# Tidying of the schedule constants and planner, a per-tile load of the first input chunk, and a two-part store of the last output chunk

A Trainium2 kernel in raw Bass, reviewed for correctness before it was run.

## The reference

~~~python
import numpy as np
import jax
import jax.numpy as jnp
def _softmax(x, axis=-1):
    return jax.nn.softmax(x, axis=axis)
def _gelu(x):
    return jax.nn.gelu(x, approximate=True)
def _silu(x):
    return jax.nn.silu(x)
def _sigmoid(x):
    return jax.nn.sigmoid(x)
def _layernorm(x, axis=-1, eps=1e-05):
    m = jnp.mean(x, axis=axis, keepdims=True)
    v = jnp.var(x, axis=axis, keepdims=True)
    return (x - m) / jnp.sqrt(v + eps)
def _scatter_add(tgt, idx, src, axis=0):
    return tgt.at[idx].add(src)
def _segment_sum(src, seg, n):
    return jax.ops.segment_sum(src, seg, n)
kernel_name = 'mk_macaron_d1_jaxref_r8_21c69f'
def setup_inputs(seed: int=0):
    np.random.seed(seed)
    _w = jnp.asarray
    def _L0_attn_setup():
        import jax, jax.numpy as jnp
        import numpy as np
        HIDDEN = 256
        HEADS = 16
        HEAD_DIM = HIDDEN // HEADS
        key = jax.random.key(seed)
        kx, kq, kk, kv, ko = jax.random.split(key, 5)
        s = 1.0 / np.sqrt(HIDDEN)
        return {'x': jax.random.normal(kx, (2, 256, HIDDEN), dtype=jnp.float32), 'Wq': jax.random.normal(kq, (HIDDEN, HIDDEN), dtype=jnp.float32) * s, 'Wk': jax.random.normal(kk, (HIDDEN, HIDDEN), dtype=jnp.float32) * s, 'Wv': jax.random.normal(kv, (HIDDEN, HIDDEN), dtype=jnp.float32) * s, 'Wo': jax.random.normal(ko, (HIDDEN, HIDDEN), dtype=jnp.float32) * s}
    _L0_attn_in = _L0_attn_setup()
    def _L0_ffn_setup():
        import jax, jax.numpy as jnp
        import numpy as np
        HID = 256
        INTER = 1024
        NEXP = 8
        TOPK = 2
        EPS = 1e-05
        def _mock_fused_moe(x, selected_experts, routing_weights, expert_weight):
            y = jnp.einsum('bsh,hd->bsd', x, expert_weight)
            scale = routing_weights.sum(axis=-1, keepdims=True)
            return y * scale
        key = jax.random.key(seed)
        ks = jax.random.split(key, 6)
        s = lambda fan_in: 1.0 / np.sqrt(fan_in)
        return {'hidden_states': jax.random.normal(ks[0], (4, 512, HID), dtype=jnp.float32), 'gate_w': jax.random.uniform(ks[1], (HID, NEXP), jnp.float32, -s(HID), s(HID)), 'up_w': jax.random.uniform(ks[2], (HID, INTER), jnp.float32, -s(HID), s(HID)), 'down_w': jax.random.uniform(ks[3], (INTER, HID), jnp.float32, -s(INTER), s(INTER)), 'expert_weight': jax.random.normal(ks[4], (HID, HID), dtype=jnp.float32), 'ln_gamma': jnp.ones((HID,), jnp.float32), 'ln_beta': jnp.zeros((HID,), jnp.float32)}
    _L0_ffn_in = _L0_ffn_setup()
    _d = {'L0_attn_x': _L0_attn_in['x'], 'L0_attn_Wq': _L0_attn_in['Wq'], 'L0_attn_Wk': _L0_attn_in['Wk'], 'L0_attn_Wv': _L0_attn_in['Wv'], 'L0_attn_Wo': _L0_attn_in['Wo'], 'L0_ffn_gate_w': _L0_ffn_in['gate_w'], 'L0_ffn_up_w': _L0_ffn_in['up_w'], 'L0_ffn_down_w': _L0_ffn_in['down_w'], 'L0_ffn_expert_weight': _L0_ffn_in['expert_weight'], 'L0_ffn_ln_gamma': _L0_ffn_in['ln_gamma'], 'L0_ffn_ln_beta': _L0_ffn_in['ln_beta']}
    _x0 = _d['L0_attn_x']
    _d['L0_attn_x'] = jax.random.normal(jax.random.fold_in(jax.random.key(seed), 1), (1, 2048, 256), dtype=_x0.dtype)
    del _x0
    return _d
def reference(L0_attn_x, L0_attn_Wq, L0_attn_Wk, L0_attn_Wv, L0_attn_Wo, L0_ffn_gate_w, L0_ffn_up_w, L0_ffn_down_w, L0_ffn_expert_weight, L0_ffn_ln_gamma, L0_ffn_ln_beta):
    def _L0_attn_ref(x, Wq, Wk, Wv, Wo):
        import jax, jax.numpy as jnp
        import numpy as np
        HIDDEN = 256
        HEADS = 16
        HEAD_DIM = HIDDEN // HEADS
        b, s, _ = x.shape
        def split_heads(t):
            return t.reshape(b, s, HEADS, HEAD_DIM).transpose(0, 2, 1, 3)
        Q = split_heads(x @ Wq.T)
        K = split_heads(x @ Wk.T)
        V = split_heads(x @ Wv.T)
        scores = jnp.einsum('bhqd,bhkd->bhqk', Q, K) / jnp.sqrt(jnp.float32(HEAD_DIM))
        causal = jnp.tril(jnp.ones((s, s), dtype=bool))
        scores = jnp.where(causal, scores, jnp.float32(-jnp.inf))
        attn = jax.nn.softmax(scores, axis=-1)
        out = jnp.einsum('bhqk,bhkd->bhqd', attn, V)
        out = out.transpose(0, 2, 1, 3).reshape(b, s, HIDDEN)
        return out @ Wo.T
    def _L0_ffn_ref(hidden_states, gate_w, up_w, down_w, expert_weight, ln_gamma, ln_beta):
        import jax, jax.numpy as jnp
        import numpy as np
        HID = 256
        INTER = 1024
        NEXP = 8
        TOPK = 2
        EPS = 1e-05
        def _mock_fused_moe(x, selected_experts, routing_weights, expert_weight):
            y = jnp.einsum('bsh,hd->bsd', x, expert_weight)
            scale = routing_weights.sum(axis=-1, keepdims=True)
            return y * scale
        residuals = hidden_states
        logits = jnp.einsum('bsh,he->bse', hidden_states, gate_w)
        routing_weights, selected_experts = jax.lax.top_k(logits, TOPK)
        h = jnp.einsum('bsh,hi->bsi', residuals, up_w)
        h = jnp.square(jax.nn.relu(h))
        shared_out = jnp.einsum('bsi,ih->bsh', h, down_w)
        moe_out = _mock_fused_moe(hidden_states, selected_experts, routing_weights, expert_weight)
        y = shared_out + moe_out
        mu = y.mean(axis=-1, keepdims=True)
        var = jnp.mean(jnp.square(y - mu), axis=-1, keepdims=True)
        return (y - mu) * jax.lax.rsqrt(var + EPS) * ln_gamma + ln_beta
    x = L0_attn_x
    x = x + 0.5 * _L0_ffn_ref(_layernorm(x, axis=-1), L0_ffn_gate_w, L0_ffn_up_w, L0_ffn_down_w, L0_ffn_expert_weight, L0_ffn_ln_gamma, L0_ffn_ln_beta)
    x = x + _L0_attn_ref(_layernorm(x, axis=-1), L0_attn_Wq, L0_attn_Wk, L0_attn_Wv, L0_attn_Wo)
    x = x + 0.5 * _L0_ffn_ref(_layernorm(x, axis=-1), L0_ffn_gate_w, L0_ffn_up_w, L0_ffn_down_w, L0_ffn_expert_weight, L0_ffn_ln_gamma, L0_ffn_ln_beta)
    return x
_drawn_inputs = setup_inputs
def setup_inputs(seed=0):
    import zlib
    import numpy as np
    out = dict(_drawn_inputs(seed))
    spreads = {'L0_ffn_ln_gamma': (1.0, 0.2), 'L0_ffn_ln_beta': (0.0, 0.1)}
    factors = {}
    for name, (base, spread) in spreads.items():
        noise = np.random.default_rng([zlib.crc32(name.encode()), seed]).standard_normal(out[name].shape)
        drawn = base * np.exp(spread * noise) if base else spread * noise
        out[name] = jnp.asarray(drawn.astype(out[name].dtype))
    for name, factor in factors.items():
        out[name] = (out[name] * factor).astype(out[name].dtype)
    return out
~~~

## The kernel before

This version passed the check below.

Parts that the change does not touch are left out, as marked.

~~~python
from contextlib import ExitStack
import concourse.bass as bass
from concourse import mybir
F32 = mybir.dt.float32
F32R = mybir.dt.float32r
BF16 = mybir.dt.bfloat16
ALU = mybir.AluOpType
ACT = mybir.ActivationFunctionType
AX = mybir.AxisListType
P = 128
S = 2048
D = 256
I = 1024
E = 8
H = 16
DH = D // H
KC = D // P
IC = I // P
CH = 512
NC = S // CH
TC = CH // P
NT = S // P
IH = I // 2
G = 4
NG = H // G
YW = D + E
PARTS = 6 * DH
NSH = 3
EPS = 1e-5
LOWEST = -3.0e38
SCALE = float(DH) ** -0.5
KB = 1024
PJ = (2, 3, 6, 7)
STACK0 = 1
IN_C2 = 1
TURN_W = 2
SEL_AT = 1
TURNING = 2
SENDING = 7
PROJ_AT = 7
PROJ_PER = 1
DIAG_COST = 300
PRO = 16
NB = 4
UNITS = [(c, g) for c in range(NC) for g in range(NG)]
NU = len(UNITS)
STEPS = [(u, kt) for u, (c, g) in enumerate(UNITS) for kt in range(TC * c + TC)]
FIRST = [sum(TC * c + TC for c, _ in UNITS[:u]) for u in range(NU + 1)]
PIECES = [(u, i, ch, pair) for u, (c, g) in enumerate(UNITS) for i in range(TC) for ch in range(c + 1) for pair in range(2)]
NR = 2
WARM = 32
TURN_X = 1
LAG = 2
LEAD = 5
STATS_AT = 2
TURN_AFTER = 1
LAST_PROJ = 2
def attention_plan():
    plan, done = [], [0]
    later, turning, sending = {}, {}, {}
    def width(s):
        u, kt = STEPS[s]
        return CH - max(0, P * (kt - TC * UNITS[u][0]))
    step_cost = [G * (2 * width(s) + 60) for s in range(len(STEPS))]
    piece_cost = []
    for u, i, ch, pair in PIECES:
        piece_cost.append(2 * CH + 60 if ch < UNITS[u][0] else 2 * P * (i + 1) + DIAG_COST)
    def at(step, *event):
        later.setdefault(step, []).append(event)
    def turns():
        for w in list(turning):
            turning[w] -= 1
            if turning[w] <= 0 or done[0] == len(PIECES):
                plan.append(("turn", w))
                del turning[w]
                sending[w] = SENDING
    def piece():
        u = PIECES[done[0]][0]
        plan.append(("max", done[0]))
        done[0] += 1
        turns()
        if done[0] == len(PIECES) or PIECES[done[0]][0] != u:
            plan.append(("top", u))
            turning[u] = TURNING
    def tick(force=False):
        if done[0] == len(PIECES):
            turns()
        for w in list(sending):
            sending[w] -= 1
            if not sending[w] or force:
                plan.append(("rows", w))
                del sending[w]
    for u, (c, g) in enumerate(UNITS):
        at(FIRST[u + 1] + LAG + 2, "inv", u)
        if g % 2:
            at(FIRST[u + 1] + LAG + 5, "norm", u)
        if g == NG - 1 and c < NC - 1:
            for k in range(TC):
                at(FIRST[u + 1] + LAG + PROJ_AT + k // PROJ_PER, "proj", (c, k))
    while done[0] < PRO:
        piece()
    tick(True)
    for s, (u, kt) in enumerate(STEPS):
        start, end = FIRST[u], FIRST[u + 1]
        if kt == 0:
            goal = min(len(PIECES), 2 * (FIRST[min(u + 2, NU)] + LEAD)) if u + 1 < NU else len(PIECES)
            ahead = sum(piece_cost[done[0]:goal])
            total = sum(step_cost[start:end - (LEAD if u == NU - 2 else 0)])
            spent = 0
            given = 0
        for j in range(G):
            plan.append(("exp", (s, j)))
            tick()
            if j == 2 and s >= LAG:
                plan.append(("pv", s - LAG))
                if STEPS[s - LAG + 1][0] != STEPS[s - LAG][0]:
                    acc = STEPS[s - LAG][0]
            spent += step_cost[s] / G
            if j == 3 and s >= LAG and STEPS[s - LAG + 1][0] != STEPS[s - LAG][0]:
                plan.append(("acc", STEPS[s - LAG][0]))
            while done[0] < goal and given + piece_cost[done[0]] / 2 <= ahead * spent / total:
                given += piece_cost[done[0]]
                piece()
        if s == end - 1:
            while done[0] < goal:
                piece()
        plan.extend(later.pop(s, []))
        if s == FIRST[NU - 2]:
            plan.append(("norm_x", None))
    for s in range(len(STEPS) - LAG, len(STEPS)):
        if s == len(STEPS) - TURN_X:
            plan.append(("turn_x", None))
        plan.append(("pv", s))
    plan.append(("acc", NU - 1))
    for s in sorted(later):
        plan.extend(later[s])
    return plan
PLAN = attention_plan()
def slots_of(plan):
    uses = [e for e in plan if e[0] in ("max", "turn", "proj")]
    return {e: z for z, e in enumerate(uses)}
SLOT = slots_of(PLAN)
PROJECTED = [SLOT[("proj", (c, TC - 1))] + 1 for c in range(NC - 1)]
SLOTS = len(SLOT)
EARLY = IN_C2 + 2 * TC
EARLY_EVENTS = [[]]
for n_events, planned in enumerate(PLAN):
    EARLY_EVENTS[-1].append(planned)
    if planned in SLOT:
        if len(EARLY_EVENTS) == EARLY:
            break
        EARLY_EVENTS.append([])
MAIN = n_events + 1
def bank_of(z):
    return 0 if z < EARLY else 4 + 2 * (z % 2)
LAST_PIECE = [max(n for n, p in enumerate(PIECES) if p[0] == u) for u in range(NU)]
def build(nc, x_in, wqT, wkT, wvT, woT, gate_w, up_w, down_w, expert_w, gamma, beta, out):
    def at(name, kb, shape, dt):
        return nc.alloc_sbuf_tensor_at(name, shape, dt, offset=16512 + int(kb * KB))
    with ExitStack() as ctx:
        def sem(name):
            return ctx.enter_context(nc.semaphore(name))
# ... lines 163 to 168 left out
        def tiny(name, shape, dt=F32):
# ... lines 170 to 174 left out
            small += -(-size // 32) * 32
            return t
        eps_t = tiny("eps_t", [P, 1])
        stat = tiny("stat", [P, TC, 6])
# ... lines 179 to 189 left out
        WU, WD, WG = KC * I, IC * D, KC * YW
        wall = at("wall", 8, [P, 2 * (WU + WD + WG)], F32R)
        wu = [wall[:, k * WU:(k + 1) * WU].rearrange("p (c n) -> p c n", c=KC) for k in range(2)]
        o = 2 * WU
        wd = [wall[:, o + k * WD:o + (k + 1) * WD].rearrange("p (c n) -> p c n", c=IC) for k in range(2)]
        o += 2 * WD
        wg = [wall[:, o + k * WG:o + (k + 1) * WG].rearrange("p (c n) -> p c n", c=KC) for k in range(2)]
        x = at("x", 52.125, [P, NT, D], F32)
        xn = at("xn", 44.125, [P, 2, TC, D], F32)
        xT = [[at(f"xT{b}{k}", 68.5 + 8 * b + 4 * k, [P, KC, CH], F32R) for k in range(2)] for b in range(2)]
        hT = [at(f"hT{k}", 85 + 16 * k, [P, IC, CH], F32R) for k in range(2)]
        relu = at("relu", 117, [P, NR, CH], F32)
        sq = at("sq", 121, [P, 2, CH], F32)
        moe = at("moe", 125, [P, 2, D], F32)
        y = at("y", 127, [P, 2, D], F32)
        yh = at("yh", 129, [P, 2, D], F32)
        raw_u = at("raw_u", 133, [P, KC, I], F32)
        raw_d = at("raw_d", 141, [P, IC, D], F32)
        raw_g = at("raw_g", 149, [P, KC, YW], F32)
        wp = [[at(f"wp{m}{k}", 154 + 4 * m + 2 * k, [P, KC, D], F32R) for k in range(2)] for m in range(3)]
        xqT = [[at(f"xqT{b}{k}", 178 + 8 * b + 4 * k, [P, KC, CH], F32R) for k in range(2)] for b in range(2)]
        parts = at("parts", 166, [P, NB, 3, CH], BF16)
        rest = at("rest", 194, [P, 2, CH], F32)
        NRE = 2
        Q = at("Q", 8.125, [P, NC, H, CH], BF16)
        K = at("K", 72.125, [P, H, S], BF16)
        V = at("V", 136.125, [P, NT, H, DH + 1], F32)
        pr = at("pr", 154, [P, 3, G, CH], F32)
        sums = at("sums", 178, [P, 2, CH], F32)
        att = at("att", 182, [P, KC, CH], F32)
        rb = at("rb", 186, [P, 2, CH], F32)
        x1t = at("x1t", 190, [P, TC, D], F32)
        mrow = at("mrow", 194, [G * TC, 2, NSH, P], BF16)
        mrest = at("mrest", 195.5, [G * TC, 2, P], F32)
        den = at("den", 196.5, [P, 2, G * CH // P], F32)
        inv = at("inv", 197, [P, 2, G * CH // P], F32)
        raw_w = at("raw_w", 198, [P, 3, KC, D], F32)
        mxp = at("mxp", 204, [P, 3, NC + 1, G, TC], F32)
        neg = at("neg", 206.5, [G * TC, 2, P], F32)
        mcol = at("mcol", 205, [P, 2, G * TC], F32)
        ones = at("ones", 205.25, [NSH, CH], BF16)
        ps = ctx.enter_context(nc.psum_tensor("ps", [P, 8, CH], F32))
        wall_d = nc.dram_tensor("wall_d", (P, 2 * (WU + WD + WG)), F32).ap()
        x1_d = nc.dram_tensor("x1_d", (S, D), F32).ap()
        x2_d = nc.dram_tensor("x2_d", (S, D), F32).ap()
        part_d = nc.dram_tensor("part_d", (2, 3, D, S), BF16).ap()
        sums_d = nc.dram_tensor("sums_d", (NU, G, 32, CH), F32).ap()
        inv_d = nc.dram_tensor("inv_d", (NU, G * CH), F32).ap()
        def rows(ap, c):
            return ap[c * CH:(c + 1) * CH, :].rearrange("(t p) d -> p t d", p=P)
        x_loaded = [[sem(f"x_loaded{f}{c}") for c in range(NC)] for f in range(2)]
        wu_loaded, wv_loaded, wd_loaded, wg_loaded, wp_loaded, wo_loaded, gb_loaded = (sem(n) for n in ("wu_loaded", "wv_loaded", "wd_loaded", "wg_loaded", "wp_loaded", "wo_loaded", "gb_loaded"))
        consts_ready = sem("consts_ready")
        w_hi, w_lo = sem("w_hi"), sem("w_lo")
        wall_stored, wall_back = sem("wall_stored"), sem("wall_back")
        gb_ready = sem("gb_ready")
        eps_ready = sem("eps_ready")
        act_own = sem("act_own")
        dve = sem("dve")
        pool = sem("pool")
        stats_done, mv_ready, sd_ready, xn_ready = sem("stats_done"), sem("mv_ready"), sem("sd_ready"), sem("xn_ready")
        turned, xT_hi, xT_lo = sem("turned"), sem("xT_hi"), sem("xT_lo")
        up_done, relu_done, sq_done, hi_done, lo_done = (sem(n) for n in ("up_done", "relu_done", "sq_done", "hi_done", "lo_done"))
        moe_done, y_done = sem("moe_done"), sem("y_done")
        route_ready, moe_scaled, y_summed = sem("route_ready"), sem("moe_scaled"), sem("y_summed")
        mv2_ready, sd2_ready, yh_ready, x_beta, x_done = (sem(n) for n in ("mv2_ready", "sd2_ready", "yh_ready", "x_beta", "x_done"))
        x1_stored = [sem(f"x1_stored{c}") for c in range(NC)]
        x2_stored = [sem(f"x2_stored{c}") for c in range(NC)]
        out_stored = sem("out_stored")
        pj_done, part_h, rest_done, part_m, part_l = (sem(n) for n in ("pj_done", "part_h", "rest_done", "part_m", "part_l"))
        vj_done, v_done, v_ones = sem("vj_done"), sem("v_done"), sem("v_ones")
        parts_stored = [sem(f"parts_stored{k}") for k in range(NB)]
        qk_loaded = [sem(f"qk_loaded{c}") for c in range(NC)]
        ones_ready, ones_loaded = sem("ones_ready"), sem("ones_loaded")
        at_start = sem("at_start")
        slot_full, slot_free = sem("slot_full"), sem("slot_free")
        top_ready, mrow_ready = sem("top_ready"), sem("mrow_ready")
        m_loaded = [sem(f"m_loaded{k}") for k in range(2)]
        qk_done, exp_done, sel_done, pv_done, acc_out = (sem(n) for n in ("qk_done", "exp_done", "sel_done", "pv_done", "acc_out"))
        sums_stored, den_loaded, inv_ready, inv_stored, norm_done = (sem(n) for n in ("sums_stored", "den_loaded", "inv_ready", "inv_stored", "norm_done"))
        att_loaded = [sem(f"att_loaded{k}") for k in range(NG)]
        rb_loaded = [sem(f"rb_loaded{k}") for k in range(NG)]
        x1t_loaded = sem("x1t_loaded")
        NF = NC
        FT = NC * TC
        def turn_no(phase, c):
            return phase * NC + c
        def diag_before(s):
            return sum(1 for u, kt in STEPS[:s] if kt >= TC * UNITS[u][0])
        DIAG = [diag_before(s) for s in range(len(STEPS) + 1)]
        block = ctx.enter_context(nc.Block())
        @block.sync
        def _(sp):
            sp.dma_start(x[:, 0:TC, :], rows(x_in, 0)).then_inc(x_loaded[0][0], 16)
            for k, loaded in enumerate((wu_loaded, wv_loaded)):
                sp.dma_start(raw_u[:, :, k * IH:(k + 1) * IH], up_w.rearrange("(c p) n -> p c n", p=P)[:, :, k * IH:(k + 1) * IH]).then_inc(loaded, 16)
            sp.dma_start(raw_g[:, :, 0:D], expert_w.rearrange("(c p) n -> p c n", p=P)).then_inc(wg_loaded, 16)
            sp.dma_start(raw_g[:, :, D:YW], gate_w.rearrange("(c p) n -> p c n", p=P)).then_inc(wg_loaded, 16)
            sp.dma_start(raw_d[:], down_w.rearrange("(c p) n -> p c n", p=P)).then_inc(wd_loaded, 16)
            sp.dma_start(x[:, TC:2 * TC, :], rows(x_in, 1)).then_inc(x_loaded[0][1], 16)
            sp.dma_start(gam[:], gamma.rearrange("(a d) -> a d", a=1).broadcast_to([P, D])).then_inc(gb_loaded, 16)
            sp.dma_start(bet[:], beta.rearrange("(a d) -> a d", a=1).broadcast_to([P, D])).then_inc(gb_loaded, 16)
            for c in range(2, NC):
                sp.dma_start(x[:, TC * c:TC * c + TC, :], rows(x_in, c)).then_inc(x_loaded[0][c], 16)
            for m, w in enumerate((wqT, wkT, wvT)):
                sp.dma_start(raw_w[:, m], w.rearrange("(c p) n -> p c n", p=P)).then_inc(wp_loaded, 16)
            sp.dma_start(wo[:], woT.rearrange("(c p) n -> p c n", p=P)).then_inc(wo_loaded, 16)
            sp.wait_ge(w_hi, 4)
            sp.wait_ge(w_lo, 4)
            sp.dma_start(wall_d, wall[:].bitcast(F32)).then_inc(wall_stored, 16)
            for c in range(NC):
                sp.wait_ge(x_done, TC * (c + 1))
                sp.dma_start(rows(x1_d, c), x[:, TC * c:TC * c + TC, :]).then_inc(x1_stored[c], 16)
            sp.wait_ge(wall_stored, 16)
            sp.wait_ge(y_summed, FT)
            for c in range(NC):
                sp.wait_ge(x1_stored[c], 16)
            sp.wait_ge(ones_ready, 1)
            sp.dma_start(K[PARTS:PARTS + NSH].rearrange("r h (a s) -> r (h a) s", s=CH), ones[:].rearrange("r (a s) -> r a s", a=1).broadcast_to([NSH, H * NC, CH])).then_inc(ones_loaded, 16)
            def stack(c):
                for k in range(NB):
                    sp.wait_ge(parts_stored[k], 16 * (c + 1))
                if c == 2:
                    sp.wait_ge(turned, 2 * NC)
                for m, dst in ((0, Q[:, c]), (1, K[:, :, c * CH:(c + 1) * CH])):
                    row = 0
                    for part in range(3):
                        src = part_d[m, :, :, c * CH:(c + 1) * CH]
                        if m == 0:
                            src = src[part:part + 1].broadcast_to([3 - part, D, CH])
                        else:
                            src = src[0:3 - part].rearrange("a (d h) s -> (a d) h s", d=DH)
                        sp.dma_start(dst[row:row + (3 - part) * DH], src).then_inc(qk_loaded[c], 16)
                        row += (3 - part) * DH
            for c in range(NC):
                for w in range(4):
# ... lines 326 to 328 left out
                    sp.dma_start(part_d[m, :, hc * P:(hc + 1) * P, c * CH:(c + 1) * CH].rearrange("a d s -> d a s"),
                                 parts[:, n % NB]).then_inc(parts_stored[n % NB], 16)
                if c == STACK0:
                    stack(0)
            stack(1)
            for k in range(2):
                sp.wait_ge(m_loaded[k], 16 * NSH)
                stack(2 + k)
            for u, (c, g) in enumerate(UNITS):
                if u == 0:
                    sp.wait_ge(vj_done, NT)
                    sp.dma_start(x1t[:], rows(x1_d, 0)).then_inc(x1t_loaded, 16)
                sp.wait_ge(acc_out, u + 1)
                sp.dma_start(sums_d[u].rearrange("j r q -> (j r) q"), sums[:, u % 2]).then_inc(sums_stored, 16)
# ... lines 343 to 349 left out
                if u == NU - 1:
                    sp.wait_ge(qk_done, G * len(STEPS))
                    for k in (1, 2):
                        sp.wait_ge(x2_stored[k], 16)
                        sp.dma_start(x[:, TC * k:TC * k + TC, :], rows(x2_d, k)).then_inc(x_loaded[1][k], 16)
                    sp.dma_start(x[:, TC * (NC - 1):NT, :], rows(x1_d, NC - 1)).then_inc(x_loaded[1][NC - 1], 16)
                sp.wait_ge(inv_ready, u + 1)
                sp.dma_start(inv_d[u].rearrange("(p q) -> p q", p=P), inv[:, u % 2]).then_inc(inv_stored, 16)
                sp.wait_ge(inv_stored, 16 * (u + 1))
                sp.dma_start(rb[64 * (g % 2):64 * (g % 2) + 64, g // 2], inv_d[u].rearrange("(j a q) -> j a q", j=G, a=1).broadcast_to([G, DH, CH])).then_inc(rb_loaded[g], 16)
                if g == 0 and c:
                    sp.wait_ge(slot_free, PROJECTED[c - 1])
                    sp.dma_start(rows(x2_d, c - 1), x1t[:]).then_inc(x2_stored[c - 1], 16)
                    sp.wait_ge(x2_stored[c - 1], 16)
                    if c < NC - 1:
                        sp.dma_start(x1t[:], rows(x1_d, c)).then_inc(x1t_loaded, 16)
                if u == NU - NG:
                    sp.wait_ge(qk_done, G * FIRST[NU - NG])
                    sp.dma_start(x[:, 0:TC, :], rows(x2_d, 0)).then_inc(x_loaded[1][0], 16)
                    sp.dma_start(wall[:].bitcast(F32), wall_d).then_inc(wall_back, 16)
            for c in range(NC):
                sp.wait_ge(x_done, FT + TC * (c + 1))
                sp.dma_start(rows(out, c), x[:, TC * c:TC * c + TC, :]).then_inc(out_stored, 16)
            sp.wait_ge(out_stored, 16 * NC)
        @block.gpsimd
        def _(gp):
            count = [0]
            def link(ins):
                count[0] += 1
                ins.then_inc(pool, 1)
                gp.wait_ge(pool, count[0])
            nc.gpsimd.memset(ident[:], 0.0).then_inc(consts_ready, 1)
            nc.gpsimd.memset(mask[:], 0.0).then_inc(consts_ready, 1)
            gp.wait_ge(consts_ready, 2)
            nc.gpsimd.affine_select(out=ident[:], in_=ident[:], compare_op=ALU.not_equal, fill=1.0, base=0,
                                    pattern=[[-1, P]], channel_multiplier=1).then_inc(consts_ready, 1)
            nc.gpsimd.affine_select(out=mask[:], in_=mask[:], compare_op=ALU.is_ge, fill=LOWEST, base=0,
                                    pattern=[[-1, P]], channel_multiplier=1).then_inc(consts_ready, 1)
            def normalise(u):
# ... lines 389 to 393 left out
            def add_output(v):
                gp.wait_ge(yh_ready, v + 1)
                link(nc.gpsimd.tensor_tensor(yh[:, v % 2], yh[:, v % 2], gam[:], ALU.mult))
                xt = x[:, v % NT]
                nc.gpsimd.tensor_tensor(xt, xt, yh[:, v % 2], ALU.add).then_inc(x_done, 1)
            def ffn(f):
                for c in range(NC):
                    n = NF * f + c
                    for i in range(IC):
                        u = IC * n + i
                        gp.wait_ge(relu_done, u + 1)
                        if u >= 2:
                            gp.wait_ge(lo_done, u - 1)
                        nc.gpsimd.tensor_tensor(sq[:, u % 2], relu[:, u % NR], relu[:, u % NR], ALU.mult).then_inc(sq_done, 1)
                    gp.wait_ge(gb_ready, 2)
                    for j in range(TC):
# ... lines 410 to 415 left out
            ffn(0)
            gp.wait_ge(y_done, FT)
            gp.wait_ge(w_lo, 4)
            gp.wait_ge(w_hi, 4)
            nc.gpsimd.memset(V[:, :, :, DH:DH + 1], 1.0).then_inc(v_ones, 1)
            for n in range(4 * NC):
                gp.wait_ge(part_m, n + 1)
                nc.gpsimd.tensor_tensor(parts[:, n % NB, 2], rest[:, n % NRE], parts[:, n % NB, 1], ALU.subtract).then_inc(part_l, 1)
            def clear_diagonal(s):
                u, kt = STEPS[s]
# ... lines 426 to 432 left out
            for event in PLAN:
                kind, what = event
                if kind == "turn":
# ... lines 436 to 442 left out
                    nc.gpsimd.tensor_tensor(mrow[:, b, 2], mrest[:, b], mrow[:, b, 1], ALU.subtract).then_inc(mrow_ready, 1)
                elif kind == "exp" and what[1] == SEL_AT and what[0]:
                    clear_diagonal(what[0] - 1)
                elif kind == "norm" and what < NU - 1:
                    normalise(what)
            clear_diagonal(len(STEPS) - 1)
            ffn(1)
        @block.scalar
        def _(act):
            def weight_hi(dst, src, loaded, n):
                act.wait_ge(loaded, n)
                nc.scalar.copy(dst, src).then_inc(w_hi, 1)
            def sqrt_of(c_no):
                act.wait_ge(mv_ready, c_no + 1)
                nc.scalar.activation(sd[:], mv[:, :, 1], ACT.Sqrt, bias=eps_t[:, 0:1]).then_inc(sd_ready, 1)
            def turned_hi(c_no, dst):
                act.wait_ge(turned, c_no + 1)
                nc.scalar.copy(dst, ps[:, 0:KC, :]).then_inc(xT_hi, 1)
            def turn_dst(t, part):
                return (xqT if NC <= t < 2 * NC else xT)[t % 2][part][:]
            def ffn(f):
                if not f:
                    sqrt_of(0)
                    weight_hi(wu[0][:, :, 0:IH], raw_u[:, :, 0:IH], wu_loaded, 16)
                    turned_hi(0, turn_dst(0, 0))
                    weight_hi(wu[0][:, :, IH:I], raw_u[:, :, IH:I], wv_loaded, 16)
                def sqrt_of_tile(v):
                    act.wait_ge(mv2_ready, v + 1)
                    nc.scalar.activation(sd2[:, v % 2:v % 2 + 1], mv2[:, v % 2, 1:2], ACT.Sqrt, bias=eps_t[:, 0:1]).then_inc(sd2_ready, 1)
                def square(u):
                    act.wait_ge(relu_done, u + 1)
                    if u >= IC and u % IC == 0:
                        act.wait_ge(y_done, TC * (u // IC))
                    nc.scalar.activation(hT[0][:, u % IC], relu[:, u % NR], ACT.Square).then_inc(hi_done, 1)
                for c in range(NC):
                    n = NF * f + c
                    t = 2 * NC * f + c
                    following = t + 1 < 3 * NC
                    for i in range(IC):
                        u = IC * n + i
                        if n == 0 and i == 4:
                            weight_hi(wg[0], raw_g[:], wg_loaded, 32)
                            weight_hi(wd[0], raw_d[:], wd_loaded, 16)
                        if n == 1 and i == 4:
                            for m in range(3):
                                weight_hi(wp[m][0][:], raw_w[:, m], wp_loaded, 48)
                        act.wait_ge(up_done, u + 1)
                        if u >= NR:
                            act.wait_ge(sq_done, u - NR + 1)
                            act.wait_ge(hi_done, u - NR + 1)
                        nc.scalar.activation(relu[:, u % NR], ps[:, 2 + u % 2, :], ACT.Relu).then_inc(relu_done, 1)
                        if i:
                            square(u - 1)
# ... lines 496 to 498 left out
                    for j in range(TC):
# ... lines 500 to 504 left out
                        if j == 0 and following:
                            sqrt_of(t + 1)
                        if j == TURN_AFTER + 1 and following:
                            if n >= 1:
                                act.wait_ge(y_done, TC * n)
# ... lines 510 to 517 left out
            for c in range(NC):
                following = c + 1 < NC
                def middle_part(n):
                    act.wait_ge(rest_done, n + 1)
                    nc.scalar.copy(parts[:, n % NB, 1], rest[:, n % NRE]).then_inc(part_m, 1)
                for w in range(4):
                    n = 4 * c + w
                    act.wait_ge(pj_done, n + 1)
                    if n >= NB:
                        act.wait_ge(parts_stored[n % NB], 16 * (n // NB))
                    nc.scalar.copy(parts[:, n % NB, 0], ps[:, PJ[n % 4], :]).then_inc(part_h, 1)
                    if w == 3 and following:
                        if c:
# ... lines 531 to 544 left out
            for k in range(NB):
                act.wait_ge(parts_stored[k], 16 * NC)
            act.wait_ge(vj_done, NT)
            act.wait_ge(act_own, 1)
            nc.scalar.activation(scratch[:], eps_t[:], ACT.Exp)
            for kind, what in PLAN:
                if kind == "exp":
                    s, j = what
                    e = G * s + j
                    u, kt = STEPS[s]
                    c = UNITS[u][0]
                    q0 = max(0, P * (kt - TC * c))
                    act.wait_ge(qk_done, e + 1)
                    if s >= 3 and j == 0:
                        act.wait_ge(pv_done, s - 2)
                    nc.scalar.activation(pr[:, s % 3, j, q0:CH], ps[:, e % 3, q0:CH], ACT.Exp, scale=SCALE).then_inc(exp_done, 1)
                elif kind == "norm_x":
                    sqrt_of(2 * NC)
                elif kind == "turn_x":
                    act.wait_ge(qk_done, G * len(STEPS))
                    act.wait_ge(slot_full, SLOTS)
                    turned_hi(2 * NC, turn_dst(2 * NC, 0))
                elif kind == "acc":
                    c, g = UNITS[what]
                    act.wait_ge(pv_done, FIRST[what + 1])
                    if what >= 2:
                        act.wait_ge(sums_stored, 16 * (what - 1))
                    nc.scalar.copy(sums[:, what % 2], ps[:, 3, :]).then_inc(acc_out, 1)
                elif kind == "rows":
                    c, g = UNITS[what]
                    act.wait_ge(mrow_ready, what + 1)
                    for a in range(NSH):
                        act.dma_start(Q[PARTS + a:PARTS + a + 1, c, G * g:G * g + G, :].rearrange("o j (i q) -> o (j i) q", q=P),
                                      mrow[:, what % 2, a, :]).then_inc(m_loaded[what % 2], 16)
            ffn(1)
        @block.vector
        def _(v_):
            count = [0]
            def link(ins):
                count[0] += 1
                ins.then_inc(dve, 1)
                v_.wait_ge(dve, count[0])
            def weight_lo(dst, src, hi, n, loaded=None, value=0):
                v_.wait_ge(w_hi, n)
                nc.vector.tensor_tensor(dst, src, hi.bitcast(F32), ALU.subtract).then_inc(w_lo, 1)
            def ln_stats(t, j):
                c = t % NC
                if j == 0:
                    if NC <= t < 2 * NC:
                        v_.wait_ge(x_done, TC * (c + 1))
                    else:
                        v_.wait_ge(x_loaded[t // (2 * NC)][c], 16)
                    if t == 3 * NC - 1:
                        v_.wait_ge(slot_free, SLOTS + TC)
                nc.vector.bn_stats(stat[:, j], x[:, TC * c + j]).then_inc(stats_done, 1)
            def ln_mean(t):
                v_.wait_ge(stats_done, TC * (t + 1))
                for j in range(TC):
                    last = nc.vector.bn_aggr(mv[:, j], stat[:, j])
                last.then_inc(mv_ready, 1)
            def ln_rows(t):
                v_.wait_ge(sd_ready, t + 1)
                link(nc.vector.reciprocal(rs[:], sd[:]))
                if t >= 2:
                    v_.wait_ge(turned, t - 1)
                for j in range(TC):
                    last = nc.vector.tensor_scalar(xn[:, t % 2, j], x[:, TC * (t % NC) + j], mv[:, j, 0:1], rs[:, j:j + 1],
                                                   ALU.subtract, ALU.mult)
                last.then_inc(xn_ready, 1)
            def layer_norm(t):
# ... lines 615 to 618 left out
            def turn_dst(t, part):
                return (xqT if NC <= t < 2 * NC else xT)[t % 2][part][:]
            def turned_lo(t):
                v_.wait_ge(xT_hi, t + 1)
                nc.vector.tensor_tensor(turn_dst(t, 1), ps[:, 0:KC, :], turn_dst(t, 0).bitcast(F32), ALU.subtract).then_inc(xT_lo, 1)
            def halve_gamma_beta():
                v_.wait_ge(gb_loaded, 32)
                nc.vector.tensor_scalar(gam[:], gam[:], 0.5, None, ALU.mult).then_inc(gb_ready, 1)
                nc.vector.tensor_scalar(bet[:], bet[:], 0.5, None, ALU.mult).then_inc(gb_ready, 1)
            def ffn(f):
                first = 2 * NC * f
                if not f:
                    layer_norm(0)
                    weight_lo(wu[1][:, :, 0:IH], raw_u[:, :, 0:IH], wu[0][:, :, 0:IH], 1)
                    turned_lo(first)
                    weight_lo(wu[1][:, :, IH:I], raw_u[:, :, IH:I], wu[0][:, :, IH:I], 2)
                def normalised(v):
                    k = v % 2
                    v_.wait_ge(sd2_ready, v + 1)
                    link(nc.vector.reciprocal(rs2[:, k:k + 1], sd2[:, k:k + 1]))
                    if v >= 2:
                        v_.wait_ge(x_done, v - 1)
                    nc.vector.tensor_scalar(yh[:, k], y[:, k], mv2[:, k, 0:1], rs2[:, k:k + 1], ALU.subtract, ALU.mult).then_inc(yh_ready, 1)
                    if v % TC == TC - 1:
                        v_.wait_ge(yh_ready, v + 1)
                        link(nc.vector.tensor_tensor(yh[:, k], yh[:, k], gam[:], ALU.mult))
                        v_.wait_ge(x_beta, v + 1)
                        nc.vector.tensor_tensor(x[:, v % NT], x[:, v % NT], yh[:, k], ALU.add).then_inc(x_done, 1)
                for c in range(NC):
                    n = NF * f + c
# ... lines 649 to 692 left out
            def inverse(u):
                v_.wait_ge(den_loaded, 16 * (u + 1))
                if u >= 2:
                    v_.wait_ge(inv_stored, 16 * (u - 1))
                nc.vector.reciprocal(inv[:, u % 2], den[:, u % 2]).then_inc(inv_ready, 1)
            def projected(c, k, z):
                v_.wait_ge(slot_full, z + 1)
# ... lines 700 to 702 left out
                else:
                    v_.wait_ge(x_loaded[1][c], 16)
                    xt = x[:, TC * c + k, :]
                nc.vector.tensor_tensor(xt, ps[:, bank_of(z), 0:D], xt, ALU.add).then_inc(slot_free, 1)
# ... lines 707 to 724 left out
            def maxima(event):
# ... lines 726 to 728 left out
                elif kind == "top":
                    c = UNITS[what][0]
                    v_.wait_ge(slot_free, SLOT[("max", LAST_PIECE[what])] + 1)
                    nc.vector.tensor_reduce(mcol[:, what % 2], mxp[:, what % 3, 0:c + 2].rearrange("p s j i -> p (j i) s"), AX.X,
                                            ALU.max).then_inc(top_ready, 1)
                elif kind == "turn":
                    z = SLOT[event]
                    v_.wait_ge(slot_full, z + 1)
                    if what >= 2:
                        v_.wait_ge(mrow_ready, what - 1)
                    nc.vector.tensor_scalar(neg[:, what % 2], ps[0:G * TC, bank_of(z), 0:P], -1.0, None, ALU.mult).then_inc(slot_free, 1)
            def early(n):
                for event in EARLY_EVENTS[n]:
# ... lines 742 to 749 left out
            for c in range(NC):
                t = NC + c
                following = c + 1 < NC
                for w in range(4):
                    n = 4 * c + w
                    v_.wait_ge(part_h, n + 1)
                    if n >= NRE:
                        v_.wait_ge(part_l, n - NRE + 1)
                    nc.vector.tensor_tensor(rest[:, n % NRE], ps[:, PJ[n % 4], :], parts[:, n % NB, 0], ALU.subtract).then_inc(rest_done, 1)
                    if c == NC - 1:
                        early(IN_C2 + w)
# ... lines 761 to 787 left out
        def _(pe):
            def turn(t):
# ... lines 790 to 797 left out
                mm.then_inc(turned, 1)
            def product(dst, lhs, rhs, chunks):
                n = 0
                for k in chunks:
# ... lines 802 to 900 left out
            for c in range(NC):
                t = NC + c
                if c == 0:
                    pe.wait_ge(relu_done, IC * NF)
                    pe.wait_ge(y_summed, FT)
                pe.wait_ge(xT_hi, t + 1)
                pe.wait_ge(xT_lo, t + 1)
# ... lines 908 to 919 left out
                for j in range(TC):
# ... lines 921 to 930 left out
                    if c == NC - 1:
                        early(IN_C2 + TC + j)
            pe.wait_ge(v_done, NT)
            pe.wait_ge(rest_done, 4 * NC)
            pe.wait_ge(slot_free, EARLY)
            pe.wait_ge(at_start, 2)
            pe.wait_ge(ones_loaded, 16)
            pe.wait_ge(wo_loaded, 16)
            for event in PLAN[MAIN:]:
                kind, what = event
# ... lines 941 to 971 left out
                elif kind == "turn_x":
                    pe.wait_ge(exp_done, G * len(STEPS))
                    turn(2 * NC)
            ffn(1)
def kernel(L0_attn_x, L0_attn_Wq, L0_attn_Wk, L0_attn_Wv, L0_attn_Wo, L0_ffn_gate_w, L0_ffn_up_w, L0_ffn_down_w,
# ... lines 977 to 996 left out
    args = [nc.dram_tensor(f"in_{n}", a.shape, mybir.dt.from_np(a.dtype), kind="ExternalInput").ap() for n, a in arrays.items()]
    res = nc.dram_tensor("res", (S, D), F32, kind="ExternalOutput").ap()
# ... lines 999 to 1002 left out
~~~

## The change

The first 512 rows of the input now arrive as four 128-row DMAs, each with its own semaphore, so the first layer-norm statistics can start when the first tile lands. The last output chunk is stored in two halves, so half of it leaves while the final two tiles are still being finished. The rest is housekeeping: tuning constants are grouped and named, the planner's counter becomes a `nonlocal` integer, and unused names, parameters and an import are removed.

~~~diff
--- before.py
+++ after.py
@@ -1,6 +1,5 @@
 from contextlib import ExitStack
-import concourse.bass as bass
 from concourse import mybir
 F32 = mybir.dt.float32
 F32R = mybir.dt.float32r
 BF16 = mybir.dt.bfloat16
@@ -29,35 +28,36 @@
 EPS = 1e-5
 LOWEST = -3.0e38
 SCALE = float(DH) ** -0.5
 KB = 1024
+NR = 2
+NRE = 2
+NB = 4
 PJ = (2, 3, 6, 7)
-STACK0 = 1
-IN_C2 = 1
-TURN_W = 2
-SEL_AT = 1
-TURNING = 2
-SENDING = 7
-PROJ_AT = 7
-PROJ_PER = 1
-DIAG_COST = 300
-PRO = 16
-NB = 4
 UNITS = [(c, g) for c in range(NC) for g in range(NG)]
 NU = len(UNITS)
 STEPS = [(u, kt) for u, (c, g) in enumerate(UNITS) for kt in range(TC * c + TC)]
 FIRST = [sum(TC * c + TC for c, _ in UNITS[:u]) for u in range(NU + 1)]
 PIECES = [(u, i, ch, pair) for u, (c, g) in enumerate(UNITS) for i in range(TC) for ch in range(c + 1) for pair in range(2)]
-NR = 2
 WARM = 32
-TURN_X = 1
+STATS_AT = 2
+TURN_AFTER = 1
+TURN_W = 2
+STACK0 = 1
+IN_C2 = 1
+LAST_PROJ = 2
 LAG = 2
 LEAD = 5
-STATS_AT = 2
-TURN_AFTER = 1
-LAST_PROJ = 2
+PRO = 16
+DIAG_COST = 300
+TURNING = 2
+SENDING = 7
+SEL_AT = 1
+INV_AT, NORM_AT, PROJ_AT = 2, 5, 7
+TURN_X = 1
 def attention_plan():
-    plan, done = [], [0]
+    plan = []
+    done = 0
     later, turning, sending = {}, {}, {}
     def width(s):
         u, kt = STEPS[s]
         return CH - max(0, P * (kt - TC * UNITS[u][0]))
@@ -69,61 +69,60 @@
         later.setdefault(step, []).append(event)
     def turns():
         for w in list(turning):
             turning[w] -= 1
-            if turning[w] <= 0 or done[0] == len(PIECES):
+            if turning[w] <= 0 or done == len(PIECES):
                 plan.append(("turn", w))
                 del turning[w]
                 sending[w] = SENDING
     def piece():
-        u = PIECES[done[0]][0]
-        plan.append(("max", done[0]))
-        done[0] += 1
+        nonlocal done
+        u = PIECES[done][0]
+        plan.append(("max", done))
+        done += 1
         turns()
-        if done[0] == len(PIECES) or PIECES[done[0]][0] != u:
+        if done == len(PIECES) or PIECES[done][0] != u:
             plan.append(("top", u))
             turning[u] = TURNING
     def tick(force=False):
-        if done[0] == len(PIECES):
+        if done == len(PIECES):
             turns()
         for w in list(sending):
             sending[w] -= 1
             if not sending[w] or force:
                 plan.append(("rows", w))
                 del sending[w]
     for u, (c, g) in enumerate(UNITS):
-        at(FIRST[u + 1] + LAG + 2, "inv", u)
+        at(FIRST[u + 1] + LAG + INV_AT, "inv", u)
         if g % 2:
-            at(FIRST[u + 1] + LAG + 5, "norm", u)
+            at(FIRST[u + 1] + LAG + NORM_AT, "norm", u)
         if g == NG - 1 and c < NC - 1:
             for k in range(TC):
-                at(FIRST[u + 1] + LAG + PROJ_AT + k // PROJ_PER, "proj", (c, k))
-    while done[0] < PRO:
+                at(FIRST[u + 1] + LAG + PROJ_AT + k, "proj", (c, k))
+    while done < PRO:
         piece()
     tick(True)
     for s, (u, kt) in enumerate(STEPS):
         start, end = FIRST[u], FIRST[u + 1]
         if kt == 0:
             goal = min(len(PIECES), 2 * (FIRST[min(u + 2, NU)] + LEAD)) if u + 1 < NU else len(PIECES)
-            ahead = sum(piece_cost[done[0]:goal])
+            ahead = sum(piece_cost[done:goal])
             total = sum(step_cost[start:end - (LEAD if u == NU - 2 else 0)])
             spent = 0
             given = 0
         for j in range(G):
             plan.append(("exp", (s, j)))
             tick()
             if j == 2 and s >= LAG:
                 plan.append(("pv", s - LAG))
-                if STEPS[s - LAG + 1][0] != STEPS[s - LAG][0]:
-                    acc = STEPS[s - LAG][0]
             spent += step_cost[s] / G
             if j == 3 and s >= LAG and STEPS[s - LAG + 1][0] != STEPS[s - LAG][0]:
                 plan.append(("acc", STEPS[s - LAG][0]))
-            while done[0] < goal and given + piece_cost[done[0]] / 2 <= ahead * spent / total:
-                given += piece_cost[done[0]]
+            while done < goal and given + piece_cost[done] / 2 <= ahead * spent / total:
+                given += piece_cost[done]
                 piece()
         if s == end - 1:
-            while done[0] < goal:
+            while done < goal:
                 piece()
         plan.extend(later.pop(s, []))
         if s == FIRST[NU - 2]:
             plan.append(("norm_x", None))
@@ -209,9 +208,8 @@
         wp = [[at(f"wp{m}{k}", 154 + 4 * m + 2 * k, [P, KC, D], F32R) for k in range(2)] for m in range(3)]
         xqT = [[at(f"xqT{b}{k}", 178 + 8 * b + 4 * k, [P, KC, CH], F32R) for k in range(2)] for b in range(2)]
         parts = at("parts", 166, [P, NB, 3, CH], BF16)
         rest = at("rest", 194, [P, 2, CH], F32)
-        NRE = 2
         Q = at("Q", 8.125, [P, NC, H, CH], BF16)
         K = at("K", 72.125, [P, H, S], BF16)
         V = at("V", 136.125, [P, NT, H, DH + 1], F32)
         pr = at("pr", 154, [P, 3, G, CH], F32)
@@ -236,10 +234,11 @@
         sums_d = nc.dram_tensor("sums_d", (NU, G, 32, CH), F32).ap()
         inv_d = nc.dram_tensor("inv_d", (NU, G * CH), F32).ap()
         def rows(ap, c):
             return ap[c * CH:(c + 1) * CH, :].rearrange("(t p) d -> p t d", p=P)
+        tile_loaded = [sem(f"tile_loaded{k}") for k in range(TC)]
         x_loaded = [[sem(f"x_loaded{f}{c}") for c in range(NC)] for f in range(2)]
-        wu_loaded, wv_loaded, wd_loaded, wg_loaded, wp_loaded, wo_loaded, gb_loaded = (sem(n) for n in ("wu_loaded", "wv_loaded", "wd_loaded", "wg_loaded", "wp_loaded", "wo_loaded", "gb_loaded"))
+        wu_loaded, wu2_loaded, wd_loaded, wg_loaded, wp_loaded, wo_loaded, gb_loaded = (sem(n) for n in ("wu_loaded", "wu2_loaded", "wd_loaded", "wg_loaded", "wp_loaded", "wo_loaded", "gb_loaded"))
         consts_ready = sem("consts_ready")
         w_hi, w_lo = sem("w_hi"), sem("w_lo")
         wall_stored, wall_back = sem("wall_stored"), sem("wall_back")
         gb_ready = sem("gb_ready")
@@ -271,18 +270,17 @@
         rb_loaded = [sem(f"rb_loaded{k}") for k in range(NG)]
         x1t_loaded = sem("x1t_loaded")
         NF = NC
         FT = NC * TC
-        def turn_no(phase, c):
-            return phase * NC + c
         def diag_before(s):
             return sum(1 for u, kt in STEPS[:s] if kt >= TC * UNITS[u][0])
         DIAG = [diag_before(s) for s in range(len(STEPS) + 1)]
         block = ctx.enter_context(nc.Block())
         @block.sync
         def _(sp):
-            sp.dma_start(x[:, 0:TC, :], rows(x_in, 0)).then_inc(x_loaded[0][0], 16)
-            for k, loaded in enumerate((wu_loaded, wv_loaded)):
+            for k in range(TC):
+                sp.dma_start(x[:, k, :], x_in[k * P:(k + 1) * P, :]).then_inc(tile_loaded[k], 16)
+            for k, loaded in enumerate((wu_loaded, wu2_loaded)):
                 sp.dma_start(raw_u[:, :, k * IH:(k + 1) * IH], up_w.rearrange("(c p) n -> p c n", p=P)[:, :, k * IH:(k + 1) * IH]).then_inc(loaded, 16)
             sp.dma_start(raw_g[:, :, 0:D], expert_w.rearrange("(c p) n -> p c n", p=P)).then_inc(wg_loaded, 16)
             sp.dma_start(raw_g[:, :, D:YW], gate_w.rearrange("(c p) n -> p c n", p=P)).then_inc(wg_loaded, 16)
             sp.dma_start(raw_d[:], down_w.rearrange("(c p) n -> p c n", p=P)).then_inc(wd_loaded, 16)
@@ -366,12 +364,16 @@
                 if u == NU - NG:
                     sp.wait_ge(qk_done, G * FIRST[NU - NG])
                     sp.dma_start(x[:, 0:TC, :], rows(x2_d, 0)).then_inc(x_loaded[1][0], 16)
                     sp.dma_start(wall[:].bitcast(F32), wall_d).then_inc(wall_back, 16)
-            for c in range(NC):
+            for c in range(NC - 1):
                 sp.wait_ge(x_done, FT + TC * (c + 1))
                 sp.dma_start(rows(out, c), x[:, TC * c:TC * c + TC, :]).then_inc(out_stored, 16)
-            sp.wait_ge(out_stored, 16 * NC)
+            for k in (0, 2):
+                t = NT - TC + k
+                sp.wait_ge(x_done, FT + t + 2)
+                sp.dma_start(rows(out, NC - 1)[:, k:k + 2], x[:, t:t + 2, :]).then_inc(out_stored, 16)
+            sp.wait_ge(out_stored, 16 * (NC + 1))
         @block.gpsimd
         def _(gp):
             count = [0]
             def link(ins):
@@ -464,9 +466,9 @@
                 if not f:
                     sqrt_of(0)
                     weight_hi(wu[0][:, :, 0:IH], raw_u[:, :, 0:IH], wu_loaded, 16)
                     turned_hi(0, turn_dst(0, 0))
-                    weight_hi(wu[0][:, :, IH:I], raw_u[:, :, IH:I], wv_loaded, 16)
+                    weight_hi(wu[0][:, :, IH:I], raw_u[:, :, IH:I], wu2_loaded, 16)
                 def sqrt_of_tile(v):
                     act.wait_ge(mv2_ready, v + 1)
                     nc.scalar.activation(sd2[:, v % 2:v % 2 + 1], mv2[:, v % 2, 1:2], ACT.Sqrt, bias=eps_t[:, 0:1]).then_inc(sd2_ready, 1)
                 def square(u):
@@ -583,20 +585,22 @@
             def link(ins):
                 count[0] += 1
                 ins.then_inc(dve, 1)
                 v_.wait_ge(dve, count[0])
-            def weight_lo(dst, src, hi, n, loaded=None, value=0):
+            def weight_lo(dst, src, hi, n):
                 v_.wait_ge(w_hi, n)
                 nc.vector.tensor_tensor(dst, src, hi.bitcast(F32), ALU.subtract).then_inc(w_lo, 1)
             def ln_stats(t, j):
                 c = t % NC
                 if j == 0:
                     if NC <= t < 2 * NC:
                         v_.wait_ge(x_done, TC * (c + 1))
-                    else:
+                    elif t:
                         v_.wait_ge(x_loaded[t // (2 * NC)][c], 16)
                     if t == 3 * NC - 1:
                         v_.wait_ge(slot_free, SLOTS + TC)
+                if t == 0:
+                    v_.wait_ge(tile_loaded[j], 16)
                 nc.vector.bn_stats(stat[:, j], x[:, TC * c + j]).then_inc(stats_done, 1)
             def ln_mean(t):
                 v_.wait_ge(stats_done, TC * (t + 1))
                 for j in range(TC):
~~~

## The check

The check is the build for the chip, then a run in the instruction-level simulator with its race detector on. The run must end, and the outputs must be finite and agree with the reference within bounds. The ways it can end:

A. it passes
B. a data race: two accesses to the same memory (SBUF, PSUM or DRAM) that nothing orders, a PSUM bank conflict among them
C. a semaphore race: a wait that different increments can meet, or an increment or clear that is not ordered with a wait and can change what the wait sees
D. deadlock or hang: instructions wait on each other for ever, whether the build finds the cycle, the simulator stops, or the run times out
E. NaN or inf turns up in an output or on the way
F. wrong values: finite, but they differ from the reference by more than the check allows
G. a read of memory that was never written or still holds another tile's data, or an access out of bounds
H. the build refuses the kernel: no space, an operand or instruction that the hardware rules do not allow, or a check of the builder such as low-precision accumulation
I. the chip stops the program with an error

## The review, before the run

**First-chunk load.** Four DMAs write `x[:, k, :]` from `x_in[k * P:(k + 1) * P, :]`. Both sides are [128, 256], and the layout matches `rows(x_in, 0)`, where row t*128+p goes to partition p, tile t. Each DMA adds 16 to its own `tile_loaded[k]`. The Trainium skill's DMA page asks for one semaphore per transfer in flight, since two transfers on one semaphore can fill each other's count. This code keeps to that.

The reader is `ln_stats(0, j)`, which now does `v_.wait_ge(tile_loaded[j], 16)` before reading `x[:, j]`.
- `x_loaded[0][0]` is never incremented now. The visible waits on that array are in `ln_stats`, where `elif t:` skips t = 0, and in `projected`, which uses index 1.
- t = 1..3 still wait on `x_loaded[0][c]`. t = 8..11 give 8 // 8 = 1 and wait on `x_loaded[1][c]`.
- Later writers of this region (the gpsimd and vector adds, the Q stack that overlays x, the reload from `x2_d`) follow vector work that has passed all four waits. The sync queue reaches Q only after `x_done` and `x1_stored`.

**Last-chunk store.** Sync waits for 20, 24 and 28 on `x_done` for c = 0..2. Then k = 0 gives t = 12 and waits for 16+12+2 = 30, and k = 2 gives t = 14 and waits for 32. Tiles 12 and 13 are global v = 28 and 29, so 30 is the right count if increments arrive in tile order.

This place deserves the least trust, because `x_done` has two incrementing engines. Gpsimd's `add_output` serves the first three tiles of a chunk, and vector serves `v % TC == TC - 1`.
- Vector's v = 31 could supply a wrong 30th increment only by passing gpsimd's v = 29. `normalised(31)` first does `v_.wait_ge(x_done, v - 1)`, which is 30, so its own increment is later.
- Gpsimd's v = 30 follows v = 29 in its own queue.
- Sync already passed 28 through the same wait as before.

The 30th increment is therefore always v = 29. The values at which vector itself waits in `normalised` already include 30, and the earlier version passed with them. Nothing writes tiles 12 or 13 afterwards, so reading `x[:, 12:14]` beside work on tiles 14 and 15 is safe.

`out_stored` gets 3 + 2 = 5 DMAs, 80 in all, and the wait is 16 * (4 + 1) = 80. `rows(out, NC - 1)[:, k:k + 2]` is [128, 2, 256], matching `x[:, t:t + 2, :]`.

**Planner.** `piece` declares `nonlocal done`; `turns` and `tick` only read it. `INV_AT` and `NORM_AT` equal the old literals 2 and 5. `PROJ_AT + k` equals `PROJ_AT + k // 1`. The dropped `acc` was never read. `PLAN`, `SLOT`, `EARLY_EVENTS` and `PROJECTED` are unchanged, so PSUM banks and slot counts are unchanged.

**Names.** Every moved constant is defined before use, and `NRE` is now global. `PROJ_PER` had one visible use, now gone. `wv_loaded` becomes `wu2_loaded` at both its sync increment and its scalar wait. The two dropped `weight_lo` parameters were unused in its body, and the visible calls pass four arguments. `turn_no` has no visible caller. The `bass` import has no visible use, but the body of `kernel` is partly out of sight; a leftover use there would stop the build at once.

**Resources and numerics.** The visible semaphores number about 104 of the 256 on the core, of which some are reserved. SBUF offsets, dtypes and arithmetic are untouched, and no new region is read before it is written.

Chances: A 0.90, B 0.02, C 0.02, D 0.02, E 0.003, F 0.01, G 0.005, H 0.02, I 0.002.

Forecast: A

## The result

The version passed the check.

## An earlier try

An earlier version of this change failed with a semaphore race:

~~~text
SemaphoreRace: DVE (I-5496) increments semaphore 150:x_done from 31 to 32 and is not ordered after SP (I-421)'s wait for it >= 31, which can be met by Pool (I-1107) (incremented it to 31) and also by this update: on hardware the wait may pass after either.
~~~

From that version to this one:

~~~diff
--- before.py
+++ after.py
@@ -362,22 +362,23 @@
                     if c < NC - 1:
                         sp.dma_start(x1t[:], rows(x1_d, c)).then_inc(x1t_loaded, 16)
                 if u == NU - NG:
                     sp.wait_ge(qk_done, G * FIRST[NU - NG])
                     sp.dma_start(x[:, 0:TC, :], rows(x2_d, 0)).then_inc(x_loaded[1][0], 16)
                     sp.dma_start(wall[:].bitcast(F32), wall_d).then_inc(wall_back, 16)
             for c in range(NC - 1):
                 sp.wait_ge(x_done, FT + TC * (c + 1))
                 sp.dma_start(rows(out, c), x[:, TC * c:TC * c + TC, :]).then_inc(out_stored, 16)
-            for k in range(NT - TC, NT):
-                sp.wait_ge(x_done, FT + k + 1)
-                sp.dma_start(out[k * P:(k + 1) * P, :], x[:, k, :]).then_inc(out_stored, 16)
-            sp.wait_ge(out_stored, 16 * (NC - 1 + TC))
+            for k in (0, 2):
+                t = NT - TC + k
+                sp.wait_ge(x_done, FT + t + 2)
+                sp.dma_start(rows(out, NC - 1)[:, k:k + 2], x[:, t:t + 2, :]).then_inc(out_stored, 16)
+            sp.wait_ge(out_stored, 16 * (NC + 1))
         @block.gpsimd
         def _(gp):
             count = [0]
             def link(ins):
                 count[0] += 1
                 ins.then_inc(pool, 1)
                 gp.wait_ge(pool, count[0])
             nc.gpsimd.memset(ident[:], 0.0).then_inc(consts_ready, 1)
             nc.gpsimd.memset(mask[:], 0.0).then_inc(consts_ready, 1)
~~~

## Why

The riskiest place is the split store of the last output chunk, because `x_done` is incremented by two engines. In `ffn(1)` the last four tiles have v = 28 to 31. Pool's `add_output` increments for 28, 29 and 30. Vector increments for 31, in the branch `if v % TC == TC - 1:`. The sync queue now waits at two values: `FT + t + 2` is 30 for t = 12 and 32 for t = 14.

The value 30 has one meaning. Vector's increment for v = 31 comes after `v_.wait_ge(x_done, v - 1)` in `normalised(31)`, which is a wait for 30. So 30 has already been reached when that increment happens, and it cannot be the one that lifts the count to 30. Pool's increment for v = 30 comes after its own v = 29 in one queue. At 30, tiles 28 and 29 are therefore done, and they are `x[:, 12]` and `x[:, 13]`, the two that the DMA reads. The value 32 needs every increment, so the order of the last two does not matter.

The earlier try decides how narrow this is. It looped `for k in range(NT - TC, NT)` and waited on `FT + k + 1`, which includes 31 for k = 14. Between 30 and 32 the remaining increments are Pool's v = 30 and Vector's v = 31. Vector waits only for 30 on `x_done` before its last add. Its other wait, `v_.wait_ge(x_beta, v + 1)`, did not order it either, since the detector reported the wait as one that `can be met by Pool (I-1107) (incremented it to 31) and also by this update`. Had Vector come first, 31 would have meant tiles 12, 13 and 15, and the DMA could have read tile 14 before Pool's last add to it. Taking the tiles in pairs drops the waits at 29 and 31, and the race is gone.

The final count matches. Three whole chunks and two halves give five DMAs of 16, or 80, and `sp.wait_ge(out_stored, 16 * (NC + 1))` asks for 80. A count left at `16 * NC` would have let sync finish with a store still in flight (not run).

The second place is the first-chunk load. Each of the four DMAs has its own `tile_loaded[k]`, and `ln_stats` waits for `tile_loaded[j]` at 16 before it reads `x[:, j]`. The later reads in `ln_rows` are on the same engine after all four waits. Nothing now increments `x_loaded[0][0]`, so the `elif t:` is needed. With a plain `else`, t = 0 would wait on it for ever (not run). One shared semaphore with a wait at 16 more for each tile would also be unsafe, because the Trainium skill's DMA page says that a later transfer's early engine completions can fill an earlier transfer's count.

The planner edits keep the values. `INV_AT` and `NORM_AT` equal the old literals, `PROJ_AT + k` equals `PROJ_AT + k // PROJ_PER` with `PROJ_PER` at 1, and `done` is rebound only under `nonlocal`.

The passing version shows that sync's wait at 30 is accepted. The evidence does not show whether the earlier try's wait at 29 would have been, since the tool text names one race. It also does not show any gain in time.

## On a chip

The pass does not show that either split saves time on a chip. The Trainium skill's DMA page gives each DMA a nearly fixed cost of about 2 µs, and by the code's shapes each first-chunk load now moves only 128 KiB; no timing is shown.

## The review in hindsight

The forecast of A was right, and the review gave least trust to the place where the earlier try had failed. The deciding step was to ask whether Vector's v = 31 could supply a wrong 30th increment, and to close it with `v_.wait_ge(x_done, v - 1)`, "which is 30, so its own increment is later". That line stands in the earlier version too; what separates this version from it is that sync no longer waits at 31.

The review did not carry the same reasoning to 31. There the wait in `normalised(31)` gives no order against Pool's v = 30, which would have shown why tile 14 is not stored at 31 but together with tile 15 at 32. This does not weaken the forecast, since sync no longer waits at 31. The checks of `x_loaded[0][0]` and of the `out_stored` total of 80 were also right.

## What to carry to other kernels

When a store is split so that it waits at finer counts, list which engine supplies each increment between the old thresholds. A threshold is safe only if just one set of increments can reach it, and that set, together with the reader's other waits, shows the producers of the data being read complete. With two engines incrementing one semaphore, a wait just below the total can be met by the wrong one, so check which increments the engines' own waits order before the chosen count, or take the total. When a load is split so that its reader can wait for single pieces, give each piece its own semaphore and replace every wait on the old one by waits on the pieces that its reader uses.
